# A change to a kernel

A Trainium2 kernel in raw Bass. Each change is traced through the code before it is run; then its result is given, and at the end why.

## The reference

~~~python
import numpy as np
import jax
import jax.numpy as jnp
def _softmax(x, axis=-1):
    return jax.nn.softmax(x, axis=axis)
def _gelu(x):
    return jax.nn.gelu(x, approximate=True)
def _silu(x):
    return jax.nn.silu(x)
def _sigmoid(x):
    return jax.nn.sigmoid(x)
def _layernorm(x, axis=-1, eps=1e-05):
    m = jnp.mean(x, axis=axis, keepdims=True)
    v = jnp.var(x, axis=axis, keepdims=True)
    return (x - m) / jnp.sqrt(v + eps)
def _scatter_add(tgt, idx, src, axis=0):
    return tgt.at[idx].add(src)
def _segment_sum(src, seg, n):
    return jax.ops.segment_sum(src, seg, n)
kernel_name = 'mk_rec_standalone_d1_rec_r8_7edb0b'
def setup_inputs(seed: int=0):
    np.random.seed(seed)
    _w = jnp.asarray
    def _rec_inputs():
        import jax
        import jax.numpy as jnp
        _rk = jax.random.key(seed)
        r_x = -0.000520686 + 1.00062 * jax.random.normal(jax.random.fold_in(_rk, 1), (512, 2, 1024), jnp.float32)
        return r_x
    r_x = _rec_inputs()
    def _L0_rec_setup():
        import jax, jax.numpy as jnp
        import numpy as np
        B, L, D, F = (1024, 2, 1024, 4096)
        key = jax.random.key(seed)
        k1, k2, k3 = jax.random.split(key, 3)
        scale = 1.0 / np.sqrt(D)
        x = jax.random.normal(k1, (B, L, D), dtype=jnp.float32)
        W_enc = jax.random.normal(k2, (L, D, F), dtype=jnp.float32) * scale
        b_enc = jnp.zeros((F,), dtype=jnp.float32)
        W_dec = jax.random.normal(k3, (L, F, D), dtype=jnp.float32) * scale
        b_dec = jnp.zeros((L, D), dtype=jnp.float32)
        return {'x': x, 'W_enc': W_enc, 'b_enc': b_enc, 'W_dec': W_dec, 'b_dec': b_dec}
    _L0_rec_all = _L0_rec_setup()
    _L0_rec_in = {k: v for k, v in _L0_rec_all.items() if k in ('W_enc', 'b_enc', 'W_dec', 'b_dec')}
    del _L0_rec_all
    return {'r_x': r_x, 'L0_rec_W_enc': _L0_rec_in['W_enc'], 'L0_rec_b_enc': _L0_rec_in['b_enc'], 'L0_rec_W_dec': _L0_rec_in['W_dec'], 'L0_rec_b_dec': _L0_rec_in['b_dec']}
def reference(r_x, L0_rec_W_enc, L0_rec_b_enc, L0_rec_W_dec, L0_rec_b_dec):
    import jax
    import jax.numpy as jnp
    def _L0_rec_ref(x, W_enc, b_enc, W_dec, b_dec):
        import jax, jax.numpy as jnp
        import numpy as np
        B, L, D, F = (1024, 2, 1024, 4096)
        f = jax.nn.relu(jnp.einsum('bld,ldf->bf', x, W_enc) + b_enc)
        x_hat = jnp.einsum('bf,lfd->bld', f, W_dec) + b_dec
        return x_hat
    y = _L0_rec_ref(r_x, L0_rec_W_enc, L0_rec_b_enc, L0_rec_W_dec, L0_rec_b_dec)
    return y
_drawn_inputs = setup_inputs
def setup_inputs(seed=0):
    import zlib
    import numpy as np
    out = dict(_drawn_inputs(seed))
    spreads = {'L0_rec_b_enc': (0.0, 0.1), 'L0_rec_b_dec': (0.0, 0.1)}
    factors = {}
    for name, (base, spread) in spreads.items():
        noise = np.random.default_rng([zlib.crc32(name.encode()), seed]).standard_normal(out[name].shape)
        drawn = base * np.exp(spread * noise) if base else spread * noise
        out[name] = jnp.asarray(drawn.astype(out[name].dtype))
    for name, factor in factors.items():
        out[name] = (out[name] * factor).astype(out[name].dtype)
    return out
~~~

## The kernel

This version passes the check below. Lines that stand in the diff are not repeated here, as marked.

~~~python
from contextlib import ExitStack
import concourse.bass as bass
from concourse import mybir
def autoencoder_kernel(nc, xT, w_enc, b_enc, w_dec, b_dec, outT):
    F32 = mybir.dt.float32
    F32R = mybir.dt.float32r
    ACT = mybir.ActivationFunctionType
    ALU = mybir.AluOpType
    P = 128
    K, B = xT.shape
    LAYERS, F, D = w_dec.shape
    HB = B // 2
    C = 512
    PAIRS = 8
    RAW = 4
    WARM = 12
    assert LAYERS == 2 and K == 2 * PAIRS * P and B == 512 and D == 2 * C and F == 8 * C
    RUNS = [("enc1", True, [0, 1, 2, 3], 0), ("enc2", False, [0, 1, 2, 3], 0), ("dec1", False, [0, 1], 0),
            ("dec2", True, [0, 1], 0), ("dec3", True, [1, 0], PAIRS), ("dec4", False, [1, 0], PAIRS)]
# ... lines 20 to 39 stand in the diff
             "dec4": [(False, 2), (False, 3), (False, 4)],
# ... lines 41 to 52 stand in the diff
    TILE_STEP = [1, 2, 3, 4, 5, 5, 6, 6]
# ... lines 54 to 60 stand in the diff
            FORMS_AT.setdefault(form_step(r, i), []).append((r, i))
    w_enc = w_enc.rearrange("l d f -> (l d) f").rearrange("(i p h) f -> i h p f", h=2, p=P)
    x_pairs = xT.rearrange("(i p h) b -> p i h b", h=2, p=P)
    with ExitStack() as ctx:
        def sbuf(name, shape, dt=F32):
            return ctx.enter_context(nc.sbuf_tensor(name, shape, dt))
        def sem(name):
            return ctx.enter_context(nc.semaphore(name))
        place = sbuf("place", [P, 76, HB])
        forms = sbuf("forms", [P, PAIRS, 2, 4, HB], F32R)
        w_raw = sbuf("w_raw", [P, RAW, 4 * C])
        w_split = sbuf("w_split", [P, 2, 2, 2, 2 * C], F32R)
        s_sum = sbuf("s_sum", [P, 2, HB])
        ident = sbuf("ident", [P, P])
        zeros = sbuf("zeros", [P, C], mybir.dt.bfloat16)
        b_enc_sb = sbuf("b_enc_sb", [P, F // P])
# ... lines 77 to 87 stand in the diff
        w_sums_done = sem("w_sums_done")
        hi_done = sem("hi_done")
        lo_done = sem("lo_done")
        form_begun = sem("form_begun")
        form_summed = sem("form_summed")
        form_hi = sem("form_hi")
        form_lo = sem("form_lo")
        multiplied = sem("multiplied")
        copied = sem("copied")
        summed = sem("summed")
        folded = sem("folded")
        transposed = sem("transposed")
        tile_out = sem("tile_out")
        tail_out = [sem("tail_out_act"), sem("tail_out_dve")]
        stored = sem("stored")
        T_PLACE = 72
        X_PLACE = [56, 60, 64, 68, 0, 4, T_PLACE, 48]
        X_AGAIN = 0
        def pair_place(r, i):
            if r < 2:
                return (X_AGAIN if r == 1 and i == PAIRS - 1 else X_PLACE[i]), 2
            q = i + RUNS[r][3]
            return (q // 4) * 16 + (q % 4) * 2, 8
        def whole(block):
            return place[:, block:block + 4, :].rearrange("p (m h) b -> p m (h b)", m=2)
        def out_place(n):
            _, kind, _, c, _ = CHUNKS[n]
            if kind in ("enc1", "enc2"):
                a, b = 8 * (1 + 2 * c), 8 * (2 + 2 * c)
                return a, b, a + 4, b + 4
            if c == 0:
                return 64, T_PLACE, 20, 68
# ... lines 120 to 125 stand in the diff
        def split(s, q, part):
            n = 2 if q == 0 or FOUR[s] else 1
            return w_split[:, s % 2, q, part, 0:n * C]
        def banks(p):
            return sums[:, 2 * p:2 * p + 2, :]
        def form_counts(r, i):
            return r * PAIRS + i + 1
        block = ctx.enter_context(nc.Block())
# ... lines 134 to 141 stand in the diff
                else:
                    row = (i // 4) * 8 * P + (i % 4) * P
                    top, low = w_dec[c, row:row + P, :], w_dec[c, row + 4 * P:row + 5 * P, :]
                if s >= RAW:
                    sp.wait_ge(lo_done, 2 * (s - RAW + 1))
                if four:
                    sp.dma_start(w_pos(s, 0, 2), top).then_inc(w_loaded[s % RAW], 16)
                    sp.dma_start(w_pos(s, 2, 2), low).then_inc(w_loaded[s % RAW], 16)
                else:
                    sp.dma_start(w_pos(s, 0), top[:, C:2 * C]).then_inc(w_loaded[s % RAW], 16)
                    sp.dma_start(w_pos(s, 1, 2), low).then_inc(w_loaded[s % RAW], 16)
            def load_x(i, block, loaded):
                sp.dma_start(whole(block), x_pairs[:, i, :, :]).then_inc(loaded, 16)
            def store(e):
                for t in range(8):
                    if e == 1:
                        sp.wait_ge(tile_out, 32 + t + 1)
                    else:
                        sp.wait_ge(tail_out[t % 2], t // 2 + 1)
# ... lines 161 to 183 stand in the diff
                    load_x(PAIRS - 1, X_AGAIN, x_loaded[PAIRS])
            store(1)
            store(0)
            sp.wait_ge(stored, 16 * 16)
        @block.gpsimd
        def _(pool):
            nc.gpsimd.memset(ident[:], 0.0).then_inc(ident_set, 1)
# ... lines 191 to 203 stand in the diff
                y11, y12, y21, y22 = out_place(n)
                pool.wait_ge(copied, COPIED[n + 1])
                fold(y11, U2)
                pool.wait_ge(summed, SUMMED[n + 1])
                fold(U3, V_PLACE)
                fold(y21, V_PLACE)
                pool.wait_ge(folded, FOLDED[n] + 48)
                fold(y12, U3)
                fold(y22, U3)
        @block.scalar
# ... lines 214 to 222 stand in the diff
                n = 2 if q == 0 or FOUR[s] else 1
                nc.scalar.copy(split(s, q, 0), w_pos(s, 2 * q, n)).then_inc(hi_done, 1)
            def form_his(r, i):
                at, kh = pair_place(r, i)
                if r < 2:
                    act.wait_ge(x_loaded[PAIRS if r == 1 and i == PAIRS - 1 else i], 16)
                else:
# ... lines 230 to 235 stand in the diff
                    act.wait_ge(form_summed, form_counts(r, i))
                    nc.scalar.copy(forms[:, i, 0, 1:4:2, :], s_sum[:]).then_inc(form_hi, 1)
                else:
                    nc.scalar.copy(forms[:, i, 0, 1, :], place[:, at + kh, :]).then_inc(form_hi, 1)
                    act.wait_ge(form_summed, form_counts(r, i))
                    nc.scalar.copy(forms[:, i, 0, 0:3:2, :], s_sum[:]).then_inc(form_hi, 1)
            def copy_out(n, k):
                kind = CHUNKS[n][1]
# ... lines 244 to 249 stand in the diff
                    dst, p = [(y22, 0), (y11, 1), (y12, 2)][k]
                    if n == 8:
                        act.wait_ge(transposed, 32)
                    else:
                        act.wait_ge(form_lo, form_counts(3, 3))
                else:
                    dst, p = [(U2, 0), (U3, 1)][k]
# ... lines 257 to 263 stand in the diff
            def tile(t):
                c, j = t // 8, t % 8
                act.wait_ge(transposed, t + 1)
                src = sums[:, 6 + t % 2, :]
                if c < 4:
                    if t == 0:
                        act.wait_ge(bias_loaded, 32)
                        act.wait_ge(form_lo, form_counts(1, PAIRS - 1))
                    at = 16 * c + 2 * j
                    col = c * 8 + j
                    nc.scalar.activation(place[:, at:at + 2, :], src, ACT.Relu,
                                         bias=b_enc_sb[:, col:col + 1]).then_inc(tile_out, 1)
                else:
                    if t == 32:
                        act.wait_ge(form_lo, form_counts(5, PAIRS - 1))
                    at = OUT_PLACE + 16 + 2 * j
# ... lines 280 to 304 stand in the diff
                for r, i in FORMS_AT.get(s, ()):
# ... lines 306 to 312 stand in the diff
                    tile(32 + j)
            for j in range(0, 8, 2):
                act.wait_ge(transposed, 40 + j + 1)
                at = OUT_PLACE + 2 * j
                nc.scalar.activation(place[:, at:at + 2, :], sums[:, TAIL_BANK[j], :], ACT.Identity,
                                     bias=b_dec_sb[:, j:j + 1]).then_inc(tail_out[0], 1)
        @block.vector
        def _(dve):
            def add(out, a, b, op=ALU.add):
# ... lines 322 to 339 stand in the diff
                n = 2 if q == 0 or FOUR[s] else 1
                add(split(s, q, 1), w_pos(s, 2 * q, n), split(s, q, 0).bitcast(F32),
                    ALU.subtract).then_inc(lo_done, 1)
            def form_sums(r, i):
                at, kh = pair_place(r, i)
                if r < 2:
                    dve.wait_ge(x_loaded[PAIRS if r == 1 and i == PAIRS - 1 else i], 16)
                else:
                    dve.wait_ge(tile_out, 16 if r < 4 else 32)
                if r or i:
                    dve.wait_ge(form_lo, form_counts(r, i) - 1)
                if RUNS[r][1]:
                    add(s_sum[:, 0, :], place[:, at + kh + 1, :], place[:, at + 1, :],
                        ALU.subtract).then_inc(form_begun, 1)
                    dve.wait_ge(form_begun, form_counts(r, i))
                    add(s_sum[:, 1, :], s_sum[:, 0, :], place[:, at, :]).then_inc(form_summed, 1)
                else:
                    add(s_sum[:], place[:, at:at + kh + 1:kh, :], place[:, at + 1:at + kh + 2:kh, :],
                        ALU.subtract).then_inc(form_begun, 1)
                    dve.wait_ge(form_begun, form_counts(r, i))
                    add(s_sum[:, 1, :], s_sum[:, 1, :], s_sum[:, 0, :],
                        ALU.subtract).then_inc(form_summed, 1)
            def form_lo_direct(r, i):
                at, kh = pair_place(r, i)
                dve.wait_ge(form_hi, 2 * form_counts(r, i) - 1)
                if RUNS[r][1]:
                    add(forms[:, i, 1, 0:3:2, :], place[:, at:at + kh + 2:kh + 1, :],
                        forms[:, i, 0, 0:3:2, :].bitcast(F32), ALU.subtract)
                else:
                    add(forms[:, i, 1, 1, :], place[:, at + kh, :],
                        forms[:, i, 0, 1, :].bitcast(F32), ALU.subtract)
            def form_lo_sums(r, i):
                dve.wait_ge(form_hi, 2 * form_counts(r, i))
                which = slice(1, 4, 2) if RUNS[r][1] else slice(0, 3, 2)
                dve.wait_ge(form_summed, form_counts(r, i))
                add(forms[:, i, 1, which, :], s_sum[:], forms[:, i, 0, which, :].bitcast(F32),
                    ALU.subtract).then_inc(form_lo, 1)
            def take_out(n, k):
# ... lines 378 to 384 stand in the diff
                    dve.wait_ge(summed, before)
                if kind == "enc1":
                    dve.wait_ge(copied, COPIED[n] + k)
                    if k == 1:
                        dve.wait_ge(multiplied, ready + 4)
                        op = add(y22, banks(3), y11, sub)
                    elif k == 2:
                        dve.wait_ge(summed, before + 1)
                        op = add(y12, y22, y12, sub)
                    else:
                        op = add(y21, y21, y22, sub)
                elif kind in ("enc2", "dec4"):
                    if n < len(CHUNKS) - 1:
# ... lines 398 to 407 stand in the diff
                        op = add(y21, banks(0), y21, sub)
                    elif k == 3:
                        op = add(y11, y11, banks(1))
                    else:
                        op = add(y12, y12, banks(2))
                else:
                    first = kind == "dec2" or n == UNBROKEN + 1
                    if k == 1:
                        dve.wait_ge(copied, COPIED[n])
                        dve.wait_ge(folded, FOLDED[n])
                        dve.wait_ge(multiplied, ready + 3)
                        op = add(y21, y22 if first else y21, banks(2), sub)
                    else:
                        dve.wait_ge(copied, COPIED[n + 1])
                        dve.wait_ge(multiplied, ready + 4)
# ... lines 423 to 461 stand in the diff
                    lo(s, 0)
                if k == 1 and kind in ("dec2", "dec3"):
# ... lines 464 to 473 stand in the diff
                    take_out(n - 1, 2)
                    take_out(n - 1, 3)
            def last_tile(j):
                dve.wait_ge(transposed, 40 + j + 1)
                at = OUT_PLACE + 2 * j
                nc.vector.tensor_scalar(place[:, at:at + 2, :], sums[:, TAIL_BANK[j], :],
                                        b_dec_sb[:, j:j + 1], None, ALU.add).then_inc(tail_out[1], 1)
            for m in range(1, 4):
                take_out(len(CHUNKS) - 1, m)
            last_tile(1)
            last_tile(3)
            take_out(len(CHUNKS) - 1, 4)
            last_tile(5)
# ... lines 487 to 509 stand in the diff
                            if copy:
                                pe.wait_ge(copied, COPIED[n - 1] + number)
                            else:
                                pe.wait_ge(summed, SUMMED[n - 1] + number)
# ... lines 514 to 529 stand in the diff
                for b in range(4):
                    at = (top if b < 2 else low) + (b % 2) * 2 + (j % 4) // 2
                    src = place[:, at, (j % 2) * P:(j % 2 + 1) * P]
                    last = nc.tensor.transpose(sums[:, bank, b * P:(b + 1) * P], src, ident[:])
                last.then_inc(transposed, 1)
            pe.wait_ge(zeros_set, 1)
# ... lines 536 to 543 stand in the diff
                    multiply(s + 1, [0])
                if n in TILED:
                    for j in range(8):
                        if TILE_STEP[j] == k:
                            t = TILED.index(n) * 8 + j
                            if t == 0:
                                pe.wait_ge(ident_set, 2)
                            if j == 0:
                                pe.wait_ge(summed, SUMMED[n])
                            if t >= 2:
                                pe.wait_ge(tile_out, t - 1)
                            transpose(n - 1, j, 6 + t % 2)
            n = len(CHUNKS) - 1
            multiply(STEPS - 2, [1])
            multiply(STEPS - 1, [1])
            multiply(STEPS - 2, [2])
            for j in range(8):
                if j == 4:
                    multiply(STEPS - 1, [2])
                pe.wait_ge(summed, SUMMED[n] + (3 if j < 4 else 4))
                if j < 2:
                    pe.wait_ge(tile_out, 38 + j + 1)
                transpose(n, j, TAIL_BANK[j])
def kernel(r_x, L0_rec_W_enc, L0_rec_b_enc, L0_rec_W_dec, L0_rec_b_dec):
    import numpy as np
    import concourse.bacc as bacc
    from concourse.bass_utils import run_bass_kernel_spmd
    x, w_enc, b_enc, w_dec, b_dec = (np.asarray(a) for a in (
        r_x, L0_rec_W_enc, L0_rec_b_enc, L0_rec_W_dec, L0_rec_b_dec))
    batch, layers, width = x.shape
    arrays = {
        "xT": np.ascontiguousarray(x.reshape(batch, layers * width).T),
        "w_enc": np.ascontiguousarray(w_enc),
        "b_enc": np.ascontiguousarray(b_enc.reshape(-1, 128).T),
        "w_dec": np.ascontiguousarray(w_dec),
        "b_dec": np.ascontiguousarray(b_dec.reshape(-1, 128).T),
    }
    nc = bacc.Bacc("TRN2", target_bir_lowering=False, num_devices=1)
    args = [nc.dram_tensor(name, a.shape, mybir.dt.from_np(a.dtype), kind="ExternalInput").ap()
            for name, a in arrays.items()]
    out = nc.dram_tensor("outT", (layers * width, batch), mybir.dt.float32, kind="ExternalOutput").ap()
    autoencoder_kernel(nc, *args, out)
    result = run_bass_kernel_spmd(nc, [arrays], core_ids=[0])
    outT = result.results[0]["outT"]
    return np.ascontiguousarray(outT.T).reshape(batch, layers, width)
~~~

## The check

Each version is built for the chip and then run in the instruction-level simulator with its race detector on. The run must end, and the outputs must be finite and agree with the reference within bounds. A version can fail by a data race, a semaphore race, a deadlock, NaN or inf, wrong values, a read of memory that it has not written, or a refusal by the build. The simulator fills memory that was never written with NaN and refuses most reads of bytes that still belong to an earlier tile. The race detector takes semaphore waits and drains, with what follows from them, as order. Queue order serves between TensorE's matmuls and transposes, except in the row-tile case below; on another engine it does not order a compute instruction's write after an earlier compute instruction's read, whatever the distance. It also counts as data races, when nothing orders them, two engines on one PSUM bank and 32-partition quadrant, reads included; two matmuls from different row tiles of one tiling mode into one bank and quadrant; and two Pool instructions in which different Q7 cores both read or both write the same 16 partitions, the cores being counted from each operand's start partition. A wait on an engine's compute instruction covers its earlier compute instructions. Most reads of SBUF or PSUM bytes last written under another tensor's name are refused, padding included.

## Change 1, to the kernel above

~~~diff
--- before.py
+++ after.py
@@ -20,20 +20,32 @@
     CHUNKS = [(r, kind, four, c, base) for r, (kind, four, cs, base) in enumerate(RUNS) for c in cs]
     UNBROKEN = 11
     EMPTIED = [0 if n == UNBROKEN else 1 for n in range(len(CHUNKS))]
-    STEPS = len(CHUNKS) * PAIRS
-    RUN_FIRST = [PAIRS * next(n for n, ch in enumerate(CHUNKS) if ch[0] == r) for r in range(len(RUNS))]
-    RUN_LAST = [PAIRS * max(n for n, ch in enumerate(CHUNKS) if ch[0] == r) for r in range(len(RUNS))]
-    FOUR = [CHUNKS[s // PAIRS][2] for s in range(STEPS)]
+    PLAIN = 2
+    TABLE = []
+    for n, (_, kind, _, c, _) in enumerate(CHUNKS):
+        short = c == 0 and kind in ("enc1", "enc2")
+        if n == 0:
+            TABLE += [(n, k, PAIRS - PLAIN + k, True) for k in range(PLAIN)]
+        TABLE += [(n, k + (PLAIN if n == 0 else 0), k, False) for k in range(PAIRS - PLAIN if short else PAIRS)]
+    STEPS = len(TABLE)
+    FIRST = [next(s for s in range(STEPS) if TABLE[s][0] == n) for n in range(len(CHUNKS))]
+    LAST = [max(s for s in range(STEPS) if TABLE[s][0] == n) for n in range(len(CHUNKS))]
+    RUN_LAST = [FIRST[max(n for n, ch in enumerate(CHUNKS) if ch[0] == r)] for r in range(len(RUNS))]
+    FOUR = [CHUNKS[t[0]][2] for t in TABLE]
+    IS_PLAIN = [t[3] for t in TABLE]
     BLOCKS = []
     for s in range(STEPS):
         before = BLOCKS[-1][1] if s else 0
-        BLOCKS.append((before + 2, before + (4 if FOUR[s] else 3)))
+        if IS_PLAIN[s]:
+            BLOCKS.append((before + 4, before + 8))
+        else:
+            BLOCKS.append((before + 2, before + (4 if FOUR[s] else 3)))
     COPIES = {"enc1": 3, "enc2": 0, "dec1": 3, "dec2": 2, "dec3": 2, "dec4": 0}
     SUMS = {"enc1": 3, "enc2": 4, "dec1": 0, "dec2": 2, "dec3": 2, "dec4": 4}
     FOLDS = {"enc1": 0, "enc2": 0, "dec1": 0, "dec2": 5, "dec3": 5, "dec4": 0}
-    FOLDED = [16 * sum(FOLDS[ch[1]] * e for ch, e in zip(CHUNKS[:n], EMPTIED))
+    FOLDED = [(80 if n else 0) + 16 * sum(FOLDS[ch[1]] * e for ch, e in zip(CHUNKS[:n], EMPTIED))
               for n in range(len(CHUNKS) + 1)]
-    COPIED = [sum(COPIES[ch[1]] * e for ch, e in zip(CHUNKS[:n], EMPTIED)) for n in range(len(CHUNKS) + 1)]
+    COPIED = [4 + sum(COPIES[ch[1]] * e for ch, e in zip(CHUNKS[:n], EMPTIED)) for n in range(len(CHUNKS) + 1)]
     SUMMED = [sum(SUMS[ch[1]] * e for ch, e in zip(CHUNKS[:n], EMPTIED)) for n in range(len(CHUNKS) + 1)]
     FREES = {"enc1": [(True, 1), (True, 2), (True, 3), (False, 1)],
              "enc2": [(False, 2), (False, 3), (False, 4)],
@@ -41,12 +53,8 @@
              "dec1": [(True, 1), (True, 2), (True, 3)],
              "dec2": [(True, 1), (True, 2), (False, 1), (False, 2)],
              "dec3": [(True, 1), (True, 2), (False, 1), (False, 2)]}
-    def by_dma(s):
-        return 4 <= s < PAIRS
     def dve_sums_of(s):
-        if by_dma(s):
-            return 2
-        return 3 if FOUR[s] else 1
+        return 0 if IS_PLAIN[s] else 3 if FOUR[s] else 1
     W_SUMS = [0]
     for s in range(STEPS):
         W_SUMS.append(W_SUMS[-1] + dve_sums_of(s))
@@ -54,7 +62,9 @@
     TILED = [n for n, ch in enumerate(CHUNKS)
              if n and (CHUNKS[n - 1][1] == "enc2" or CHUNKS[n - 1][1] == "dec4")]
     def form_step(r, i):
-        return i - 1 if r == 0 else RUN_LAST[r - 1] + 2 + (11 * i + 3) // 7
+        return [0, 1, 1, 2, 3, 4, 5, 7][i] if r == 0 else RUN_LAST[r - 1] + 2 + (11 * i + 3) // 7
+    FORMS_FRESH = {n for n, ch in enumerate(CHUNKS)
+                   if n == 0 or CHUNKS[n - 1][0] != ch[0] or ch[1] in ("enc1", "enc2") and ch[3] == 1}
     FORMS_AT = {}
     for r in range(len(RUNS)):
         for i in range(PAIRS):
@@ -77,11 +87,10 @@
         b_dec_sb = sbuf("b_dec_sb", [P, LAYERS * D // P])
         sums = ctx.enter_context(nc.psum_tensor("sums", [P, 8, C], F32))
         w_loaded = [sem(f"w_loaded{s}") for s in range(RAW)]
-        w_summed = [sem(f"w_summed{s}") for s in range(RAW)]
         x_loaded = [sem(f"x_loaded{i}") for i in range(PAIRS + 1)]
         piece_loaded = [sem(f"piece_loaded{i}") for i in range(3)]
-        begun_hi = sem("begun_hi")
-        begun_lo = sem("begun_lo")
+        plain_hi = sem("plain_hi")
+        plain_lo = sem("plain_lo")
         bias_loaded = sem("bias_loaded")
         zeros_set = sem("zeros_set")
         ident_set = sem("ident_set")
@@ -120,6 +129,7 @@
             return 0, 8, 12, 4
         V_PLACE, U2, U3 = 16, 24, 28
         OUT_PLACE = 32
+        D_PLACE = [24, 28, 32, 36]
         TAIL_BANK = [6, 7, 0, 1, 2, 3, 4, 5]
         def w_pos(s, p, n=1):
             return w_raw[:, s % RAW, p * C:(p + n) * C]
@@ -134,8 +144,8 @@
         @block.sync
         def _(sp):
             def load_w(s):
-                _, kind, four, c, base = CHUNKS[s // PAIRS]
-                i = s % PAIRS + base
+                _, kind, four, c, base = CHUNKS[TABLE[s][0]]
+                i = TABLE[s][2] + base
                 if kind in ("enc1", "enc2"):
                     cols = slice(c * 2 * C, (c + 1) * 2 * C)
                     top, low = w_enc[i, 0, :, cols], w_enc[i, 1, :, cols]
@@ -161,23 +171,27 @@
                     row = e * D + t * P
                     src = OUT_PLACE + e * 16 + 2 * t
                     sp.dma_start(outT[row:row + P, :], place[:, src:src + 2, :]).then_inc(stored, 16)
-            first_x = whole(X_PLACE[0])
-            sp.dma_start(first_x[:, 0, :], x_pairs[:, 0, 0, :]).then_inc(piece_loaded[0], 16)
-            sp.dma_start(w_pos(0, 0), w_enc[0, 0, :, 0:C]).then_inc(piece_loaded[1], 16)
-            sp.dma_start(first_x[:, 1, :], x_pairs[:, 0, 1, :]).then_inc(x_loaded[0], 16)
-            sp.dma_start(w_pos(0, 1), w_enc[0, 0, :, C:2 * C]).then_inc(piece_loaded[2], 16)
-            sp.dma_start(w_pos(0, 3), w_enc[0, 1, :, C:2 * C]).then_inc(w_loaded[0], 16)
-            sp.dma_start(w_pos(0, 2), w_enc[0, 1, :, 0:C]).then_inc(w_loaded[0], 16)
-            for s in range(1, RAW):
-                load_x(s, X_PLACE[s], x_loaded[s])
-                load_w(s)
+            i = TABLE[0][2]
+            first_x = whole(X_PLACE[i])
+            sp.dma_start(first_x[:, 0, :], x_pairs[:, i, 0, :]).then_inc(piece_loaded[0], 16)
+            sp.dma_start(w_pos(0, 0), w_enc[i, 0, :, 0:C]).then_inc(piece_loaded[1], 16)
+            sp.dma_start(w_pos(0, 1), w_enc[i, 0, :, C:2 * C]).then_inc(piece_loaded[2], 16)
+            sp.dma_start(first_x[:, 1, :], x_pairs[:, i, 1, :]).then_inc(x_loaded[i], 16)
+            sp.dma_start(w_pos(0, 2, 2), w_enc[i, 1, :, 0:2 * C]).then_inc(w_loaded[0], 32)
+            load_x(TABLE[1][2], X_PLACE[TABLE[1][2]], x_loaded[TABLE[1][2]])
+            load_w(1)
+            load_x(0, X_PLACE[0], x_loaded[0])
+            load_x(1, X_PLACE[1], x_loaded[1])
+            load_w(2)
+            load_x(2, X_PLACE[2], x_loaded[2])
+            load_w(3)
             sp.dma_start(b_enc_sb[:], b_enc).then_inc(bias_loaded, 16)
             sp.dma_start(b_dec_sb[:], b_dec).then_inc(bias_loaded, 16)
-            for s in range(RAW, PAIRS):
-                load_x(s, X_PLACE[s], x_loaded[s])
-                load_w(s)
+            for i in range(3, PAIRS - PLAIN):
+                load_x(i, X_PLACE[i], x_loaded[i])
+                load_w(i + 1)
             again = form_step(1, 4) + RAW
-            for s in range(PAIRS, STEPS):
+            for s in range(PAIRS - PLAIN + 1, STEPS):
                 load_w(s)
                 if s == again:
                     sp.wait_ge(form_lo, form_counts(1, 4))
@@ -191,13 +205,18 @@
             pool.wait_ge(ident_set, 1)
             nc.gpsimd.affine_select(out=ident[:], in_=ident[:], compare_op=ALU.not_equal, fill=1.0,
                                     base=0, pattern=[[-1, P]], channel_multiplier=1).then_inc(ident_set, 1)
-            for s in range(PAIRS):
-                if by_dma(s):
-                    pool.wait_ge(w_loaded[s % RAW], 32 * (s // RAW + 1))
-                    pool.dma_start(w_pos(s, 1), w_pos(s, 0),
-                                   accum_op=ALU.add).then_inc(w_summed[s % RAW], 16)
             def fold(dst, src):
                 pool.dma_start(whole(dst), whole(src), accum_op=ALU.add).then_inc(folded, 16)
+            y11, y12, y21, y22 = out_place(0)
+            d11, d12, d21, d22 = D_PLACE
+            pool.wait_ge(copied, 4)
+            pool.wait_ge(summed, SUMMED[1])
+            pool.dma_start(whole(y22), whole(y12)).then_inc(folded, 16)
+            fold(y11, d11)
+            fold(y21, d21)
+            pool.wait_ge(folded, 48)
+            fold(y22, d22)
+            fold(y12, d12)
             for n, (_, kind, _, _, _) in enumerate(CHUNKS):
                 if not FOLDS[kind] or not EMPTIED[n]:
                     continue
@@ -214,9 +233,7 @@
         def _(act):
             def hi(s, q):
                 act.wait_ge(w_loaded[s % RAW], 32 * (s // RAW + 1))
-                if by_dma(s):
-                    act.wait_ge(w_summed[s % RAW], 16)
-                if q or not by_dma(s):
+                if not IS_PLAIN[s]:
                     act.wait_ge(w_sums_done, W_SUMS[s + 1])
                 if s >= 2:
                     act.wait_ge(multiplied, BLOCKS[s - 2][q])
@@ -230,6 +247,8 @@
                     act.wait_ge(tile_out, 16 if r < 4 else 32)
                 if r > 0:
                     act.wait_ge(multiplied, BLOCKS[RUN_LAST[r - 1] + i][1])
+                elif i >= PAIRS - PLAIN:
+                    act.wait_ge(multiplied, BLOCKS[i - PAIRS + PLAIN][1])
                 if RUNS[r][1]:
                     nc.scalar.copy(forms[:, i, 0, 0:3:2, :],
                                    place[:, at:at + kh + 2:kh + 1, :]).then_inc(form_hi, 1)
@@ -244,6 +263,8 @@
                 y11, y12, y21, y22 = out_place(n)
                 if kind == "enc1":
                     dst, p = [(y11, 0), (y12, 1), (y21, 2)][k]
+                    if n == 1:
+                        act.wait_ge(folded, 80)
                     if n >= 2:
                         act.wait_ge(form_lo, form_counts(0, 7) if n == 2 else form_counts(1, 3))
                 elif kind == "dec1":
@@ -257,7 +278,7 @@
                     act.wait_ge(form_lo, form_counts(3, PAIRS - 1))
                     act.wait_ge(summed, SUMMED[n])
                     act.wait_ge(folded, FOLDED[n])
-                act.wait_ge(multiplied, BLOCKS[n * PAIRS + PAIRS - 1][0] - 2 + p + 1)
+                act.wait_ge(multiplied, BLOCKS[LAST[n]][0] - 2 + p + 1)
                 negative = kind != "enc1" and dst in (y22, U3)
                 nc.scalar.activation(whole(dst), banks(p), ACT.Copy,
                                      scale=-1.0 if negative else 1.0).then_inc(copied, 1)
@@ -280,25 +301,39 @@
                     col = D // P + j
                     nc.scalar.activation(place[:, at:at + 2, :], src, ACT.Identity,
                                          bias=b_dec_sb[:, col:col + 1]).then_inc(tile_out, 1)
-            at, kh = pair_place(0, 0)
+            def plain_copy(k):
+                act.wait_ge(multiplied, BLOCKS[PLAIN - 1][0] + k + 1)
+                nc.scalar.copy(whole(D_PLACE[k]), banks(k)).then_inc(copied, 1)
+            i = TABLE[0][2]
+            at, _ = pair_place(0, i)
             act.wait_ge(piece_loaded[0], 16)
-            nc.scalar.copy(forms[:, 0, 0, 0, :], place[:, at, :]).then_inc(begun_hi, 1)
+            nc.scalar.copy(forms[:, i, 0, 0:2, :], place[:, at:at + 2, :]).then_inc(plain_hi, 1)
             act.wait_ge(piece_loaded[1], 16)
-            nc.scalar.copy(split(0, 0, 0)[:, 0:C], w_pos(0, 0)).then_inc(begun_hi, 1)
-            act.wait_ge(x_loaded[0], 16)
-            nc.scalar.copy(forms[:, 0, 0, 2, :], place[:, at + kh + 1, :]).then_inc(form_hi, 1)
-            act.wait_ge(form_summed, 1)
-            nc.scalar.copy(forms[:, 0, 0, 1:4:2, :], s_sum[:]).then_inc(form_hi, 1)
-            act.wait_ge(w_sums_done, 1)
+            nc.scalar.copy(split(0, 0, 0)[:, 0:C], w_pos(0, 0)).then_inc(plain_hi, 1)
+            act.wait_ge(piece_loaded[2], 16)
             nc.scalar.copy(split(0, 0, 0)[:, C:2 * C], w_pos(0, 1)).then_inc(hi_done, 1)
+            act.wait_ge(x_loaded[i], 16)
+            nc.scalar.copy(forms[:, i, 0, 2:4, :], place[:, at + 2:at + 4, :]).then_inc(plain_hi, 1)
             for s in range(STEPS):
-                n, k = s // PAIRS, s % PAIRS
+                n, k = TABLE[s][0:2]
+                if s == PLAIN:
+                    plain_copy(0)
                 if s:
                     hi(s, 0)
+                if s == PLAIN:
+                    plain_copy(1)
+                    plain_copy(2)
                 emptied = n > 0 and EMPTIED[n - 1]
                 if emptied and k == 1 and COPIES[CHUNKS[n - 1][1]] > 2:
                     copy_out(n - 1, 2)
                 hi(s, 1)
+                if s == 0:
+                    i = TABLE[1][2]
+                    at, _ = pair_place(0, i)
+                    act.wait_ge(x_loaded[i], 16)
+                    nc.scalar.copy(forms[:, i, 0, :, :], place[:, at:at + 4, :]).then_inc(plain_hi, 1)
+                if s == PLAIN:
+                    plain_copy(3)
                 if emptied and k == 0 and COPIES[CHUNKS[n - 1][1]] > 1:
                     copy_out(n - 1, 0)
                     copy_out(n - 1, 1)
@@ -306,7 +341,7 @@
                     form_his(r, i)
                 for m in TILED:
                     for j in range(8):
-                        if s == m * PAIRS + TILE_STEP[j] + 2:
+                        if s == FIRST[m] + TILE_STEP[j] + 2:
                             tile(TILED.index(m) * 8 + j)
             for j in range(8):
                 if TILE_STEP[j] + 2 >= PAIRS:
@@ -322,18 +357,16 @@
                 return nc.vector.tensor_tensor(out, a, b, op)
             def w_sums(s):
                 first = W_SUMS[s]
+                if IS_PLAIN[s]:
+                    return
                 dve.wait_ge(w_loaded[s % RAW], 32 * (s // RAW + 1))
-                if by_dma(s):
-                    dve.wait_ge(w_summed[s % RAW], 16)
-                else:
-                    dst, src = (1, 0) if FOUR[s] else (0, 2)
-                    add(w_pos(s, dst), w_pos(s, dst), w_pos(s, src)).then_inc(w_sums_done, 1)
-                    if not FOUR[s]:
-                        return
-                    first += 1
-                    dve.wait_ge(w_sums_done, first)
+                dst, src = (1, 0) if FOUR[s] else (0, 2)
+                add(w_pos(s, dst), w_pos(s, dst), w_pos(s, src)).then_inc(w_sums_done, 1)
+                if not FOUR[s]:
+                    return
+                dve.wait_ge(w_sums_done, first + 1)
                 add(w_pos(s, 3), w_pos(s, 3), w_pos(s, 1)).then_inc(w_sums_done, 1)
-                dve.wait_ge(w_sums_done, first + 1)
+                dve.wait_ge(w_sums_done, first + 2)
                 add(w_pos(s, 2), w_pos(s, 2), w_pos(s, 3)).then_inc(w_sums_done, 1)
             def lo(s, q):
                 dve.wait_ge(hi_done, 2 * s + q + 1)
@@ -378,7 +411,7 @@
                 kind = CHUNKS[n][1]
                 y11, y12, y21, y22 = (whole(at) for at in out_place(n))
                 u2, v = whole(U2), whole(V_PLACE)
-                ready = BLOCKS[n * PAIRS + PAIRS - 1][0] - 2
+                ready = BLOCKS[LAST[n]][0] - 2
                 before = SUMMED[n]
                 sub = ALU.subtract
                 if k == 1 and before:
@@ -398,10 +431,11 @@
                         dve.wait_ge(multiplied, ready + (1 if k <= 2 else k - 1))
                     else:
                         dve.wait_ge(multiplied, BLOCKS[STEPS - 3][1] + 2 * (1 if k <= 2 else k - 1))
-                    if kind == "dec4":
-                        dve.wait_ge(folded, FOLDED[n])
+                    first_chunk = kind == "enc2" and CHUNKS[n][3] == 0
+                    if kind == "dec4" or first_chunk:
+                        dve.wait_ge(folded, 80 if first_chunk else FOLDED[n])
                     if k == 1:
-                        op = add(y22, y12 if kind == "enc2" else y22, banks(0), sub)
+                        op = add(y22, y12 if kind == "enc2" and not first_chunk else y22, banks(0), sub)
                     elif k == 2 and kind == "enc2":
                         op = add(y21, y21, banks(0))
                     elif k == 2:
@@ -423,39 +457,37 @@
                         op = add(v, banks(3), u2, sub)
                 op.then_inc(summed, 1)
             nc.vector.memset(zeros[:], 0.0).then_inc(zeros_set, 1)
-            at, kh = pair_place(0, 0)
-            dve.wait_ge(begun_hi, 1)
-            add(forms[:, 0, 1, 0, :], place[:, at, :], forms[:, 0, 0, 0, :].bitcast(F32),
-                ALU.subtract).then_inc(begun_lo, 1)
-            dve.wait_ge(begun_hi, 2)
+            i = TABLE[0][2]
+            at, _ = pair_place(0, i)
+            dve.wait_ge(plain_hi, 1)
+            add(forms[:, i, 1, 0:2, :], place[:, at:at + 2, :], forms[:, i, 0, 0:2, :].bitcast(F32),
+                ALU.subtract).then_inc(plain_lo, 1)
+            dve.wait_ge(plain_hi, 2)
             add(split(0, 0, 1)[:, 0:C], w_pos(0, 0), split(0, 0, 0)[:, 0:C].bitcast(F32),
-                ALU.subtract).then_inc(begun_lo, 1)
-            form_sums(0, 0)
-            dve.wait_ge(piece_loaded[2], 16)
-            add(w_pos(0, 1), w_pos(0, 1), w_pos(0, 0)).then_inc(w_sums_done, 1)
-            dve.wait_ge(form_hi, 1)
-            add(forms[:, 0, 1, 2, :], place[:, at + kh + 1, :], forms[:, 0, 0, 2, :].bitcast(F32),
-                ALU.subtract)
-            form_lo_sums(0, 0)
+                ALU.subtract).then_inc(plain_lo, 1)
             dve.wait_ge(hi_done, 1)
             add(split(0, 0, 1)[:, C:2 * C], w_pos(0, 1), split(0, 0, 0)[:, C:2 * C].bitcast(F32),
                 ALU.subtract).then_inc(lo_done, 1)
-            dve.wait_ge(w_loaded[0], 32)
-            dve.wait_ge(w_sums_done, 1)
-            add(w_pos(0, 3), w_pos(0, 3), w_pos(0, 1)).then_inc(w_sums_done, 1)
-            dve.wait_ge(w_sums_done, 2)
-            add(w_pos(0, 2), w_pos(0, 2), w_pos(0, 3)).then_inc(w_sums_done, 1)
+            dve.wait_ge(plain_hi, 3)
+            add(forms[:, i, 1, 2:4, :], place[:, at + 2:at + 4, :], forms[:, i, 0, 2:4, :].bitcast(F32),
+                ALU.subtract).then_inc(plain_lo, 1)
+            lo(0, 1)
+            i = TABLE[1][2]
+            at, _ = pair_place(0, i)
+            dve.wait_ge(plain_hi, 4)
+            add(forms[:, i, 1, :, :], place[:, at:at + 4, :], forms[:, i, 0, :, :].bitcast(F32),
+                ALU.subtract).then_inc(plain_lo, 1)
             for s in range(STEPS):
-                n, k = s // PAIRS, s % PAIRS
+                n, k = TABLE[s][0:2]
                 kind = CHUNKS[n - 1][1] if n and EMPTIED[n - 1] else None
                 if k == 1 and kind in ("enc2", "dec4"):
                     for m in range(1, 5):
                         take_out(n - 1, m)
                 if k == 1 and kind in ("dec2", "dec3"):
                     take_out(n - 1, 1)
-                for r, i in FORMS_AT.get(s, ()):
+                for r, i in FORMS_AT.get(s, ())[:1]:
                     form_sums(r, i)
-                late = s < PAIRS or k == 1 and kind in ("dec2", "dec3")
+                late = s < PLAIN + 2 or k == 1 and kind in ("dec2", "dec3")
                 if s + 1 < STEPS and not late:
                     w_sums(s + 1)
                 if s:
@@ -464,10 +496,13 @@
                     take_out(n - 1, 2)
                 if k == 1 and kind == "enc1":
                     take_out(n - 1, 1)
-                lo(s, 1)
+                if s:
+                    lo(s, 1)
                 if late:
                     w_sums(s + 1)
-                for r, i in FORMS_AT.get(s, ()):
+                for at_once, (r, i) in enumerate(FORMS_AT.get(s, ())):
+                    if at_once:
+                        form_sums(r, i)
                     form_lo_direct(r, i)
                     form_lo_sums(r, i)
                 if k == 1 and kind == "enc1":
@@ -487,23 +522,43 @@
             last_tile(7)
         @block.tensor
         def _(pe):
+            def split_product(out, form, cols, slot, w_hi, w_lo, start, stop):
+                for m in range(2):
+                    v_hi = forms[:, slot, 0, form, m * P:(m + 1) * P]
+                    v_lo = forms[:, slot, 1, form, m * P:(m + 1) * P]
+                    nc.tensor.matmul(out[:, m, :], v_hi, w_hi[:, cols], start=start, stop=False)
+                    nc.tensor.matmul(out[:, m, :], v_lo, w_hi[:, cols], start=False, stop=False)
+                    last = nc.tensor.matmul(out[:, m, :], v_hi, w_lo[:, cols], start=False, stop=stop)
+                last.then_inc(multiplied, 1)
+            def multiply_plain(s):
+                slot = TABLE[s][2]
+                for q in range(2):
+                    for d in ((0, 2, 1, 3) if q == 0 else (0, 1, 2, 3)):
+                        if s == 0 and q == 0 and d == 0:
+                            pe.wait_ge(plain_lo, 2)
+                        elif s == 0 and q == 0 and d == 1:
+                            pe.wait_ge(lo_done, 1)
+                        elif d == 0:
+                            pe.wait_ge(hi_done, 2 * s + q + 1)
+                            pe.wait_ge(lo_done, 2 * s + q + 1)
+                            pe.wait_ge(plain_lo, 3 if s == 0 else 4)
+                        cols = slice((d % 2) * C, (d % 2 + 1) * C)
+                        split_product(banks(d), 2 * q + d // 2, cols, slot, split(s, q, 0), split(s, q, 1),
+                                      s == 0 and q == 0, s == PLAIN - 1 and q == 1)
             def multiply(s, products):
-                n, k = s // PAIRS, s % PAIRS
-                r, kind, four, c, _ = CHUNKS[n]
-                if n * PAIRS == RUN_FIRST[r] and s > 0:
-                    pe.wait_ge(form_lo, form_counts(r, k))
+                n, k, slot, _ = TABLE[s]
+                r, kind = CHUNKS[n][0:2]
+                if n in FORMS_FRESH:
+                    pe.wait_ge(form_lo, form_counts(r, slot))
                 for p in products:
                     q = p // 2
-                    if s == 0 and p == 0:
-                        pe.wait_ge(begun_lo, 2)
-                    elif s == 0 and p == 1:
-                        pe.wait_ge(form_lo, 1)
-                        pe.wait_ge(lo_done, 1)
-                    elif p % 2 == 0:
+                    if p % 2 == 0:
                         pe.wait_ge(hi_done, 2 * s + q + 1)
                         pe.wait_ge(lo_done, 2 * s + q + 1)
-                    begins = k == 0 and n != UNBROKEN + 1
-                    if begins and n > 0:
+                    begins = (s == FIRST[n] or s == PLAIN) and n != UNBROKEN + 1
+                    if s == PLAIN:
+                        pe.wait_ge(copied, p + 1)
+                    elif begins and n > 0:
                         old = FREES[CHUNKS[n - 1][1]]
                         if p < len(old):
                             copy, number = old[p]
@@ -514,16 +569,8 @@
                         elif kind == "dec2":
                             pe.wait_ge(tile_out, 32)
                     cols = slice((p % 2) * C, (p % 2 + 1) * C)
-                    w_hi, w_lo = split(s, q, 0)[:, cols], split(s, q, 1)[:, cols]
-                    for m in range(2):
-                        out = sums[:, 2 * p + m, :]
-                        v_hi = forms[:, k, 0, p, m * P:(m + 1) * P]
-                        v_lo = forms[:, k, 1, p, m * P:(m + 1) * P]
-                        nc.tensor.matmul(out, v_hi, w_hi, start=k == 0 and n != UNBROKEN + 1, stop=False)
-                        nc.tensor.matmul(out, v_lo, w_hi, start=False, stop=False)
-                        last = nc.tensor.matmul(out, v_hi, w_lo, start=False,
-                                                stop=k == PAIRS - 1 and n != UNBROKEN)
-                    last.then_inc(multiplied, 1)
+                    split_product(banks(p), p, cols, slot, split(s, q, 0), split(s, q, 1),
+                                  begins, s == LAST[n] and n != UNBROKEN)
             def transpose(n, j, bank):
                 y11, y12, y21, y22 = out_place(n)
                 top, low = (y11, y21) if j < 4 else (y12, y22)
@@ -536,8 +583,10 @@
             for _ in range(WARM):
                 nc.tensor.matmul(sums[:, 7, :], zeros[:, 0:P], zeros[:], start=True, stop=True)
             for s in range(STEPS):
-                n, k = s // PAIRS, s % PAIRS
-                if s < STEPS - 2:
+                n, k = TABLE[s][0:2]
+                if IS_PLAIN[s]:
+                    multiply_plain(s)
+                elif s < STEPS - 2:
                     multiply(s, range(4 if FOUR[s] else 3))
                 elif s == STEPS - 2:
                     multiply(s, [0])
~~~

### Trace

1. Hunks in order.
- Tables: chunk 0 gets two "plain" steps; chunk 0 and the first enc2 chunk lose pairs 6 and 7. BLOCKS, COPIED and FOLDED shift.
- `by_dma`, `w_summed`, `begun_*` go; `plain_hi` and `plain_lo` come. `form_step` for run 0 changes; `FORMS_FRESH` and `D_PLACE` are new.
- SP: load order, and one load with increment 32. Pool: the accumulating weight DMAs go; five DMAs onto chunk 0's outputs come.
- ACT: prelude, `plain_copy`, extra waits on `folded` and `multiplied`. DVE: prelude, form order, the chunk 4 sums. PE: `split_product`, `multiply_plain`, new `begins`.

2. Tables. Chunk 0 takes s=0,1 (pairs 6,7) and s=2..7 (pairs 0..5). n=1..3 take 8..31, n=4 takes 32..37, n=5 starts at 38 and n=8 at 62. BLOCKS is (4,8), (12,16), (18,20). `multiply_plain` makes eight `multiplied` increments per step, four per q, so the counts agree.

3. Plain algebra. `whole` puts h=0 in place rows +0,+1 (two batch halves) and h=1 in +2,+3. The form index `2 * q + d // 2` takes row parity q and batch half d//2; `cols` takes column half d%2. So d=0..3 are d11, d12, d21, d22. `transpose` uses y11,y21 for the first four column tiles, the same naming. `load_w` puts top in positions 0,1 and low in 2,3, matching `split(s, q, ·)`.

4. Prelude order. ACT: `plain_hi` 1 (forms 0:2), 2 (first weight half), `hi_done` 1, `plain_hi` 3 (forms 2:4), then `hi(0,1)` gives `hi_done` 2 and pair 7 gives `plain_hi` 4. DVE waits 1, 2, `hi_done` 1, 3, `hi_done` 2, 4 in that order. Neither waits on the other backwards. PE at s=0, q=0 runs d=0,2 after `plain_lo` 2 (column half 0 only), d=1,3 after `lo_done` 1; q=1 needs `hi_done` 2, `lo_done` 2, `plain_lo` 3; s=1 needs `plain_lo` 4. Each operand's low part follows its high part through DVE, so all reads are covered.

5. Does `then_inc(w_loaded[0], 32)` from one DMA break the count? The Trainium skill's DMA page says the sequencer adds the excess for a larger multiple of 16; 32 still needs all engines' increments. ACT's `hi(0,1)` waits 32, and `load_w(4)` waits `lo_done` 2, which follows that wait. No second increment can meet it.

6. Raw weights. `load_w(4)` waits `lo_done` 2, `load_w(5)` 4, `load_w(6)` 6; the loop resumes at 7, so none is skipped or doubled. x pairs: 6, 7, 0, 1, 2, 3, 4, 5, each once. Pair 5 queues behind `load_w(5)` (`lo(1,1)`), needed by forms at s=4. This closes without a cycle.

7. Are forms 6 and 7 overwritten while the plain matmuls read them? Steps for run 0 are [0,1,1,2,3,4,5,7]. At s=5 pair 6 waits `BLOCKS[0][1]` = 8, at s=7 pair 7 waits 16: the ends of plain steps 0 and 1. DVE's low parts wait `form_hi`, which follows. Ordered.

8. Two forms at s=1. DVE does `form_sums(0,1)`, `lo(1,0)`, `lo(1,1)`, `w_sums(2)`, the lows of (0,1), then `form_sums(0,2)`, which waits `form_lo` 2. `s_sum` is therefore rewritten only after ACT's read. ACT does `form_his(0,1)` then `(0,2)`. (0,0) now runs in the loop at s=0, so `form_hi` still gives two per form and `form_begun` one.

9. PSUM turnover at s=2. `plain_copy(k)` waits 12+k+1; q=1 of s=1 issues d=0..3, so 13..16 match the banks. PE waits `copied` p+1 before each start. ACT order is copy 0, `hi(2,0)`, copies 1,2, `hi(2,1)`, copy 3. `hi(2,1)` needs only `multiplied` 8 and `w_sums(2)`, done by DVE in s=1. No deadlock. Starts come once per bank: at s=0, q=0 and again at s=2; the stop at s=1, q=1 ends the first group.

10. D blocks 24..39 against others: x sits at 0..7, 48..51, 56..75, chunk 0's outputs at 8..23. Chunk 1's outputs are 24, 32, 28, 36, the same bytes as D. ACT's `if n == 1: act.wait_ge(folded, 80)` stands before its copies, and DVE's y22 write waits `copied` 8, one past `COPIED[1]` = 7. Closed by those waits.

11. Pool. It waits `copied` 4 and `summed` 3; sum 3 follows `copied` 7. Then y22 <- y12, y11 += d11, y21 += d21, disjoint; `folded` 48 needs all three; then y22 += d22, y12 += d12. The DMA page warns that an accumulate beside another access loses data; the 48 separates both y12 and y22 uses. Total 80, matching FOLDED.

12. Could dec2 folds meet a wait for 80? They need `COPIED[11]`, which follows ACT's wait at n=1 and, through `act.wait_ge(summed, SUMMED[n])`, DVE's wait at chunk 4. No.

13. Chunk 4 values. Previously y22 = y12 - bank 0. Now y22 holds y12 + d22 and op is y22 - bank 0; y21 and y11 add their banks; y12 adds bank 2. The plain parts enter each output once, positively, and DVE waits 80 first.

14. Later steps. Run 1 forms fall at 26,28,29,31,32,34,35,37; slot i waits BLOCKS[24+i], its last use. Chunk 4 uses slots 0..5; slots 6,7 first at s=44,45, and n=5 lies in `FORMS_FRESH`. n=1 likewise waits for slots 6,7. The reload is at s=36 after `form_lo` 13; `form_his(1,7)` comes at 37. The first tile is at 41, after form 15. Later runs' form steps (56.., 72.., 88.., 104..) do not collide.

15. Operand legality: the copies are fp32 to float32r on ACT, PSUM to SBUF on ACT, and SBUF-to-SBUF on Pool's queue. Tensor sizes are unchanged.

16. No fault stands. The riskiest access is chunk 1's reuse of the D blocks, closed by `act.wait_ge(folded, 80)`; next is y12's accumulate, closed by `pool.wait_ge(folded, 48)`. The forecast is a pass, with slight doubt over the 32 increment in the builder.

Verdict before the run: it passes the check (chance of passing: 85 in 100).

### Result

The version passed the check. It also gave the right result on a Trainium2 chip.

## Why change 1 passed

A near version deadlocked:

~~~text
DeadlockException: Deadlock detected!
simulate(): machine quiescent with 18 timeline(s) still parked — deadlock:
  core 0 I-1950: parked on SemWait { wait: SyncWait { sync_type: semaphore, id: 116, ant_name: Some("plain_hi"), wait_mode: sem_ge_imm, wait_value: Some(4), wait_reg: None }, receive_overhead_ns: 7 }
  core 0 I-3629: parked on SemWait { wait: SyncWait { sync_type: semaphore, id: 122, ant_name: Some("hi_done"), wait_mode: sem_ge_imm, wait_value: Some(3), wait_reg: None }, receive_overhead_ns: 12 }
[cut]
~~~

From that version to this one (the hunks that bear on the fault; 4 others are left out):

~~~diff
--- before.py
+++ after.py
@@ -315,9 +317,4 @@
             for s in range(STEPS):
                 n, k = TABLE[s][0:2]
-                if s == 1:
-                    i = TABLE[1][2]
-                    at, _ = pair_place(0, i)
-                    act.wait_ge(x_loaded[i], 16)
-                    nc.scalar.copy(forms[:, i, 0, :, :], place[:, at:at + 4, :]).then_inc(plain_hi, 1)
                 if s == PLAIN:
                     plain_copy(0)
@@ -331,4 +328,9 @@
                     copy_out(n - 1, 2)
                 hi(s, 1)
+                if s == 0:
+                    i = TABLE[1][2]
+                    at, _ = pair_place(0, i)
+                    act.wait_ge(x_loaded[i], 16)
+                    nc.scalar.copy(forms[:, i, 0, :, :], place[:, at:at + 4, :]).then_inc(plain_hi, 1)
                 if s == PLAIN:
                     plain_copy(3)
~~~

The easiest break is the start, where ACT and DVE wait on each other. DVE's prelude ends with `dve.wait_ge(plain_hi, 4)`, and only after it does the s=0 loop run `form_sums(0,0)`, which raises `form_summed`. ACT's `form_his(0,0)`, also at s=0, waits for `form_summed` 1. So ACT must issue the fourth `plain_hi` copy before it. The block `if s == 0:` after `hi(s, 1)` does that. It needs only `x_loaded[7]`, and `hi(0,1)` before it needs `w_loaded[0]` 32; SP issues these loads without waiting on either engine.

The near version held the same copy under `if s == 1:`. ACT then stopped in `form_his(0,0)`, never reaching s=1, and DVE stopped on `plain_hi` 4. The message shows I-1950 parked on that value, likely DVE. I-3629 on `hi_done` 3 is likely PE at s=1, `2 * s + q + 1` = 3, since `hi(1,0)` never came. ACT's own wait is in the cut part, so likely `form_summed`.

The rule comes from the code: an engine's later instruction cannot supply a count that another engine needs before releasing its earlier one. The pass on the chip is a separate run from the simulator's.

The trace in hindsight. The forecast was right. Step 4 decided it: `hi(0,1)`, then pair 7 giving `plain_hi` 4, against DVE's waits in order. It left out that ACT's next instructions, `form_his(0,0)`, wait for `form_summed` 1, so it did not say why the copy's place matters. Step 14's "after form 15" holds only if forms are counted from 0: the first tile waits for `form_lo` to reach `form_counts(1, PAIRS - 1)`, which is 16. Step 12 holds: page and diff together show `act.wait_ge(summed, SUMMED[n])` in the last `else` branch of `copy_out`, which serves dec2 and dec3. The result settles the doubt over the increment of 32: the build and both runs accept it.

To carry over. When a prologue is moved into a loop over several engines, list each engine's instructions up to the first cross wait, and check that every awaited increment stands ahead of the wait that the other engine must release.
